# A change to a kernel

A Trainium2 kernel in Tile for eight cores. Each change is traced through the code before it is run; then its result is given, and at the end why.

## The inputs

From the reference program:

~~~python
kernel_name = 'mk_adj_resnorm_d1_adj_128_269211'
_drawn_inputs = setup_float32
def setup_float32(seed: int = 0):
    np.random.seed(seed)
    _w = jnp.asarray
    def _rec_inputs():
        import jax
        import jax.numpy as jnp
        _gk = jax.random.key(0)
        x = -9.806e-05 + 1 * jax.random.normal(jax.random.fold_in(_gk, 1), (8192, 128), jnp.float32)
        _a = jax.random.bernoulli(jax.random.fold_in(_gk, 2), 0.00390625, (8192, 8192))
        _a = jnp.logical_or(_a, jnp.eye(8192, dtype=bool))
        _af = _a.astype(jnp.float32)
        _af = _af * jax.random.uniform(jax.random.fold_in(_gk, 3), (8192, 8192), jnp.float32, 0.05, 1)
        adj = _af
        return x, adj
    x, adj = _rec_inputs()
    def _L0_gnn_setup():
        import jax, jax.numpy as jnp
        import numpy as np
        def _lap_mul(A, x):
            d = 1.0 / jnp.sqrt(jnp.sum(A, axis=-1))
            return d[:, None] * (A @ (d[:, None] * x))
        key = jax.random.key(0)
        k1, k2, k3, k4, k5, k6 = jax.random.split(key, 6)
        N, D_IN, D_OUT = (4096, 128, 128)
        x = jax.random.normal(k1, (N, D_IN), dtype=jnp.float32)
        A = jax.random.uniform(k2, (N, N), dtype=jnp.float32)
        s1 = 1.0 / np.sqrt(D_IN)
        W1 = jax.random.uniform(k3, (D_IN, D_OUT), minval=-s1, maxval=s1, dtype=jnp.float32)
        b1 = jax.random.uniform(k4, (D_OUT,), minval=-s1, maxval=s1, dtype=jnp.float32)
        W2 = jax.random.uniform(k5, (D_IN, D_OUT), minval=-s1, maxval=s1, dtype=jnp.float32)
        b2 = jax.random.uniform(k6, (D_OUT,), minval=-s1, maxval=s1, dtype=jnp.float32)
        return {'x': x, 'A': A, 'W1': W1, 'b1': b1, 'W2': W2, 'b2': b2, 'sigma': 1, 'k': 4}
    _L0_gnn_all = _L0_gnn_setup()
    _L0_gnn_in = {k: v for k, v in _L0_gnn_all.items() if k in ('W1', 'b1', 'W2', 'b2', )}
    del _L0_gnn_all
    return {
        "x": x,
        "adj": adj,
        "L0_gnn_W1": _L0_gnn_in["W1"],
        "L0_gnn_b1": _L0_gnn_in["b1"],
        "L0_gnn_W2": _L0_gnn_in["W2"],
        "L0_gnn_b2": _L0_gnn_in["b2"],
    }
def setup_float32(seed=0):
    import zlib
    import numpy as np
    out = dict(_drawn_inputs(seed))
    spreads = {}
    factors = {}
    for name, (base, spread) in spreads.items():
        noise = np.random.default_rng([zlib.crc32(name.encode()), seed]).standard_normal(out[name].shape)
        drawn = base * np.exp(spread * noise) if base else spread * noise
        out[name] = jnp.asarray(drawn.astype(out[name].dtype))
    for name, factor in factors.items():
        out[name] = (out[name] * factor).astype(out[name].dtype)
    return out
def setup_inputs():
    return {k: jnp.asarray(v).astype(jnp.bfloat16) for k, v in setup_float32(0).items()}
~~~

## The kernel

This version passes the check below. Lines that stand in the diff are not repeated here, as marked.

~~~python
import concourse.bass as bass
import concourse.tile as tile
from concourse import mybir
from concourse.masks import make_identity
F32 = mybir.dt.float32
BF16 = mybir.dt.bfloat16
FP16 = mybir.dt.float16
I32 = mybir.dt.int32
U32 = mybir.dt.uint32
U16 = mybir.dt.uint16
# ... lines 11 to 24 stand in the diff
        inc = cc.remote_dma_broadcast_einops(out, in_, remote_sem=recv, repeat=pattern)
        cc.wait_inc(recv, inc, acquire=[out])
def kernel(tc, ins, outs):
# ... lines 28 to 42 stand in the diff
        nc.vector.memset(ones_bf[:], 1.0)
        ones_f = cp.tile([128, 128], F32, name="ones_f")
        nc.vector.memset(ones_f[:], 1.0)
        neghalf = cp.tile([128, 128], F32, name="neghalf")
        nc.vector.memset(neghalf[:], -0.5)
        zero_bf = cp.tile([128, 512], BF16, name="zero_bf")
        nc.vector.memset(zero_bf[:], 0.0)
        ones_row = cp.tile([128, 128], BF16, name="ones_row")
# ... lines 51 to 279 stand in the diff
~~~

## The check

Each version is built for the chip and then run in the instruction-level simulator with its race detector on. The run must end, and the outputs must be finite and agree with the reference within bounds. A version can fail by a data race, a semaphore race, a deadlock, NaN or inf, wrong values, a read of memory that it has not written, or a refusal by the build. The simulator fills memory that was never written with NaN and refuses most reads of bytes that still belong to an earlier tile. Tile gives a tile its slot at its first write; tiles of one tag take their slots in the order in which the code first writes them, while other ready work may be reordered; a deadlock over slots is found when the kernel is built. The race detector takes semaphore waits and drains, with what follows from them, as order. Queue order serves between TensorE's matmuls and transposes, except in the row-tile case below; on another engine it does not order a compute instruction's write after an earlier compute instruction's read, whatever the distance. It also counts as data races, when nothing orders them, two engines on one PSUM bank and 32-partition quadrant, reads included; two matmuls from different row tiles of one tiling mode into one bank and quadrant; and two Pool instructions in which different Q7 cores both read or both write the same 16 partitions, the cores being counted from each operand's start partition. A wait on an engine's compute instruction covers its earlier compute instructions. Most reads of SBUF or PSUM bytes last written under another tensor's name are refused, padding included.

## Change 1, to the kernel above

~~~diff
--- before.py
+++ after.py
@@ -11,14 +11,15 @@
 ACTF = mybir.ActivationFunctionType
 OP = mybir.AluOpType
 AX = mybir.AxisListType
+ET = mybir.EngineType
 ALL8 = [list(range(8))]
 NT = 8
-NB = 64
+PE_SUM = (3, 6)
+KB = 1024
+A0, B0, C0, D0 = 0, 16 * KB, 32 * KB, 56 * KB
+DSIZE = 14 * KB
 def input_shard_spec():
-    return {
-        "adj": (("core_a", "core_b", "hbm"), None),
-        "x": (("core_a", "core_b", "hbm"), None),
-    }
+    return {"adj": (("core_a", "core_b", "hbm"), None)}
 def _allgather(tc, out, in_, pattern="R p f -> S p R f"):
     with tc.collective(replica_groups=ALL8, shared_outs=[out], sems=1) as cc:
         (recv,) = cc.sems
@@ -28,15 +29,32 @@
     nc = tc.nc
     adj, x = ins["adj"], ins["x"]
     out = outs[0]
-    adj_t = adj.rearrange("(p t) j -> t p j", t=NT)
-    out_v = out.rearrange("(r p t) d -> p r t d", r=8, p=128)
+    adj_v = adj.rearrange("(G c i q) (R g m) -> G c q g i R m", G=4, c=4, i=32, q=2, R=8, g=4, m=256)
+    out_v = out.rearrange("(r g c i q) d -> c g i r (q d)", r=8, g=4, c=4, i=32, q=2)
+    xt_v = x.rearrange("(r g c i q) d -> g c q i r d", r=8, g=4, c=4, i=32, q=2)
     with (
         tc.sbuf_pool(name="const", bufs=1) as cp,
+        tc.sbuf_pool(name="ov", bufs=1) as ov,
         tc.psum_pool(name="ps", bufs=1) as pp,
         tc.tile_pool(name="dram", bufs=1, space=bass.MemoryType.DRAM) as dp,
     ):
         nc.scalar.preload_act_table_set("natural_log_exp_and_others")
-        AT = cp.tile([128, NB, 1024], BF16, name="AT")
+        pid = nc.scalar.partition_id()
+        AT = cp.tile([128, 32, 1024], U32, name="AT")
+        ATb = AT[:].bitcast(BF16).rearrange("p b (i two) -> p b i two", two=2)
+        xown = cp.tile([128, NT, 128], BF16, name="xown")
+        xo = x[bass.ds(pid * 1024, 1024), :].rearrange("(g c i q) d -> g i c (q d)", g=4, c=4, i=32, q=2)
+        for g in range(4):
+            nc.scalar.dma_start(out=xown[32 * g:32 * g + 32].rearrange("p (c q) d -> p c (q d)", q=2), in_=xo[g])
+        W1 = cp.tile([128, 128], BF16, name="W1")
+        W2 = cp.tile([128, 128], BF16, name="W2")
+        b1c = cp.tile([128, 1], BF16, name="b1c")
+        b1f = cp.tile([128, 1], F32, name="b1f")
+        b2r = cp.tile([128, 128], BF16, name="b2r")
+        nc.scalar.dma_start(out=W1[:], in_=ins["L0_gnn_W1"][:, :])
+        nc.scalar.dma_start(out=W2[:], in_=ins["L0_gnn_W2"][:, :])
+        nc.scalar.dma_start(out=b1c[:], in_=ins["L0_gnn_b1"].rearrange("(p o) -> p o", o=1))
+        nc.scalar.dma_start(out=b2r[:], in_=ins["L0_gnn_b2"].rearrange("(o d) -> o d", o=1).to_broadcast([128, 128]))
         ident = cp.tile([128, 128], BF16, name="ident")
         make_identity(nc, ident[:])
         ones_bf = cp.tile([128, 1], BF16, name="ones_bf")
@@ -51,229 +69,287 @@
         nc.vector.memset(ones_row[:], 1.0)
         lnb = cp.tile([128, 1], F32, name="lnb")
         nc.vector.memset(lnb[:], 1e-5)
-        W1 = cp.tile([128, 128], BF16, name="W1")
-        W2 = cp.tile([128, 128], BF16, name="W2")
-        b1c = cp.tile([128, 1], BF16, name="b1c")
-        b1f = cp.tile([128, 1], F32, name="b1f")
-        b2r = cp.tile([128, 128], BF16, name="b2r")
-        xown = cp.tile([128, NT, 128], BF16, name="xown")
-        nc.scalar.dma_start(out=xown[:], in_=x.rearrange("(p t) d -> p t d", t=NT))
-        nc.scalar.dma_start(out=W1[:], in_=ins["L0_gnn_W1"][:, :])
-        nc.scalar.dma_start(out=W2[:], in_=ins["L0_gnn_W2"][:, :])
-        nc.scalar.dma_start(out=b1c[:], in_=ins["L0_gnn_b1"].rearrange("(p o) -> p o", o=1))
-        nc.scalar.dma_start(out=b2r[:], in_=ins["L0_gnn_b2"].rearrange("(o d) -> o d", o=1).to_broadcast([128, 128]))
-        nc.vector.tensor_copy(b1f[:], b1c[:])
+        io128i = cp.tile([128, 128], I32, name="io128i")
+        nc.gpsimd.iota(io128i[:], pattern=[[1, 128]], base=0, channel_multiplier=0)
+        io128 = cp.tile([128, 128], BF16, name="io128")
+        nc.gpsimd.tensor_copy(io128[:], io128i[:])
+        pi = cp.tile([128, 1], I32, name="pi")
+        nc.gpsimd.iota(pi[:], pattern=[[0, 1]], base=0, channel_multiplier=1)
+        pm = cp.tile([128, 1], I32, name="pm")
+        nc.vector.tensor_scalar(pm[:], pi[:], 31, None, op0=OP.bitwise_and)
+        pf = cp.tile([128, 1], F32, name="pf")
+        nc.vector.tensor_copy(pf[:], pm[:])
+        na1 = cp.tile([128, 1], F32, name="na1")
+        na2 = cp.tile([128, 1], F32, name="na2")
+        nc.vector.tensor_scalar(na1[:], pf[:], 1.0, -1.0, op0=OP.is_ge, op1=OP.mult)
+        nc.vector.tensor_scalar(na2[:], pf[:], 2.0, -1.0, op0=OP.is_ge, op1=OP.mult)
+        qb = cp.tile([128, 4, 8], I32, name="qb")
+        for q in range(4):
+            nc.gpsimd.iota(qb[:, q, :], pattern=[[0, 8]], base=(q % 2) * 4096 + 512 * (q // 2), channel_multiplier=0)
         rsum = cp.tile([128, NT], F32, name="rsum")
         zT = cp.tile([128, 1024], BF16, name="zT")
         nbias = cp.tile([128, NT], F32, name="nbias")
+        eps = cp.tile([128, NT], F32, name="eps")
         d2v = cp.tile([128, NT], F32, name="d2v")
+        idx = cp.tile([128, NT, 4], U32, name="idx")
+        Sall = cp.tile([128, NT, 4], F32, name="Sall")
         acc = pp.tile([128, 1024], F32, name="acc")
+        def wk(name):
+            return pp.tile([128, 1024], F32, name=name, tag="wk", bufs=3)
         def zero_acc(a):
             for h in range(2):
                 nc.tensor.matmul(a[:, h * 512:(h + 1) * 512], ones_row[:], zero_bf[:], start=True, stop=False)
         def inv_sqrt(dst, src, bias=0.0):
             nc.scalar.activation(dst, src, ACTF.Ln, bias=bias)
             nc.scalar.activation(dst, dst, ACTF.Exp, scale=-0.5)
-        with (
-            tc.sbuf_pool(name="p1", bufs=1) as p1,
-            tc.sbuf_pool(name="stgp", bufs=8) as stgp,
-            tc.sbuf_pool(name="junkp", bufs=2) as jp,
-        ):
-            dbc = p1.tile([128, 1024], F32, name="dbc")
-            y1 = [p1.tile([128, 8, 128], BF16, name=f"y1_{t}") for t in range(NT)]
+        def a_block(R, s, u, v):
+            return ATb[:, R * 4 + s // 2, u:v, s % 2]
+        zall = [ov.tile([128, 8, 512], BF16, name=f"zall{h}", offset=A0 + 8 * KB * h) for h in range(2)]
+        y1 = [ov.tile([128, 8, 128], BF16, name=f"y1_{t}", offset=B0 + 2 * KB * t) for t in range(NT)]
+        sel = ov.tile([128, 4, 128], F32, name="sel", offset=D0 + 6 * KB)
+        dbc = [ov.tile([128, 512], F32, name=f"dbc{h}", offset=D0 + 2 * KB * h) for h in range(2)]
+        hT = ov.tile([128, 1024], BF16, name="hT", offset=D0 + 4 * KB)
+        nc.gpsimd.memset(sel[:], 0.0)
+        for G in range(4):
+            nc.vector.tensor_scalar(sel[:, G, G * 32:(G + 1) * 32], io128[:, 0:32], pf[:], None, op0=OP.is_equal)
+        def product1(piece, u, v, last=False):
+            for r in range(8):
+                nc.tensor.matmul(acc[:, u:v], y1[piece][:, r, :], a_block(r, piece, u, v), start=False, stop=last and r == 7)
+        def prod_cols(piece, n):
+            product1(piece, 0, min(n * 128, 512))
+            if n > 4:
+                product1(piece, 512, n * 128)
+        with tc.manual_schedule(engines={ET.PE, ET.Activation, ET.DVE}):
             zero_acc(acc)
-            def product(piece, i0, i1, last):
-                for r in range(8):
-                    for c0 in range(i0 * 128, i1 * 128, 512):
-                        c0e = c0
-                        c1 = min(c0 + 512, i1 * 128)
-                        if c0 // 512 != (c1 - 1) // 512:
-                            mid = (c0 // 512 + 1) * 512
-                            rngs = [(c0, mid), (mid, c1)]
-                        else:
-                            rngs = [(c0, c1)]
-                        for (u, v) in rngs:
-                            nc.tensor.matmul(acc[:, u:v], y1[piece][:, r, :], AT[:, r * 8 + piece, u:v],
-                                             start=False, stop=last and r == 7)
+            junk = ov.tile([128, 2048], BF16, name="junk", offset=A0 + 8 * KB)
+            dgs = [None] * NT
+            def dbc_mm(t):
+                dps = wk("dps")
+                nc.tensor.matmul(dps[:, :128], ones_f[:], dgs[t][:], start=True, stop=True)
+                nc.scalar.activation(dbc[t // 4][:, (t % 4) * 128:(t % 4 + 1) * 128], dps[:, :128], ACTF.Copy)
             for t in range(NT):
-                rs = p1.tile([128, 4], F32, name=f"rs{t}")
-                rps = pp.tile([128, 512], F32, name="rps", tag="misc", bufs=1)
-                for c in range(4):
-                    stg = stgp.tile([128, 2048], BF16, name="stg")
-                    nc.sync.dma_start(out=stg[:], in_=adj_t[t, :, c * 2048:(c + 1) * 2048])
-                    tp = pp.tile([128, 16, 128], BF16, name="tp", tag="wk", bufs=2)
-                    sv = stg[:].rearrange("p (r q t) -> p r t q", r=2, t=NT)
-                    for b in range(16):
-                        nc.tensor.transpose(tp[:, b, :], sv[:, b // 8, b % 8, :], ident[:])
-                    nc.vector.tensor_copy(AT[:, c * 16:(c + 1) * 16, t * 128:(t + 1) * 128], tp[:])
-                    if c < 3:
-                        junk = jp.tile([128, 2048], BF16, name="junk")
-                        nc.scalar.activation(junk[:], stg[:], ACTF.Copy, accum_out=rs[:, c:c + 1])
-                    else:
-                        for b in range(16):
-                            nc.tensor.matmul(rps[:, 0:1], AT[:, c * 16 + b, t * 128:(t + 1) * 128], ones_bf[:],
-                                             start=(b == 0), stop=(b == 15))
-                r1 = p1.tile([128, 1], F32, name=f"r1_{t}")
-                nc.vector.tensor_scalar(r1[:], rps[:, 0:1], rs[:, 0:1], rs[:, 1:2], op0=OP.add, op1=OP.add)
-                nc.vector.tensor_add(rsum[:, t:t + 1], r1[:], rs[:, 2:3])
-                dt_ = p1.tile([128, 1], F32, name=f"d_{t}")
-                inv_sqrt(dt_[:], rsum[:, t:t + 1])
-                ysrc = p1.tile([128, 128], BF16, name=f"ysrc{t}")
-                nc.vector.tensor_scalar(ysrc[:], xown[:, t, :], dt_[:], None, op0=OP.mult)
+                part = ov.tile([128, 4], F32, name=f"part{t}", offset=D0 + 8 * KB + 32 * t)
+                for G in range(4):
+                    n = t * 4 + G
+                    stg = ov.tile([128, 2048], BF16, name=f"stg{n}", offset=C0 + 4 * KB * (n % 6))
+                    for g in range(4):
+                        nc.sync.dma_start(out=stg[32 * g:32 * g + 32, :].rearrange("p (r m) -> p r m", r=8),
+                                          in_=adj_v[G, t // 2, t % 2, g])
+                    i0 = t * 128 + G * 32
+                    nc.vector.transpose(AT[:, :, i0:i0 + 32], stg[:].bitcast(U32).rearrange("p (c i) -> p c i", i=32))
+                    if t not in PE_SUM:
+                        nc.scalar.activation(junk[:], stg[:], ACTF.Copy, accum_out=part[:, G:G + 1])
+                for pc in range(t - 1):
+                    product1(pc, t * 128, (t + 1) * 128)
+                rp = wk("rp")
+                if t in PE_SUM:
+                    for b in range(64):
+                        nc.tensor.matmul(rp[:, 0:1], ATb[:, b // 2, t * 128:(t + 1) * 128, b % 2], ones_bf[:],
+                                         start=(b == 0), stop=(b == 63))
+                else:
+                    for G in range(4):
+                        nc.tensor.matmul(rp[:, 0:1], sel[:, G, :], part[:, G:G + 1], start=(G == 0), stop=(G == 3))
+                dt_ = ov.tile([128, 1], F32, name=f"d_{t}", offset=D0 + 8 * KB + 512 + 32 * t)
+                inv_sqrt(dt_[:], rp[:, 0:1])
+                ysrc = ov.tile([128, 128], BF16, name=f"ysrc{t}", offset=D0 + 9 * KB + 256 * (t % 2))
+                nc.scalar.activation(ysrc[:], xown[:, t, :], ACTF.Copy, scale=dt_[:])
                 _allgather(tc, y1[t][:], ysrc[:])
-                dg = p1.tile([128, 128], F32, name=f"dg{t % 2}")
-                nc.vector.tensor_scalar(dg[:], ident[:], dt_[:], None, op0=OP.mult)
-                dps = pp.tile([128, 512], F32, name="dps", tag="misc", bufs=1)
-                nc.tensor.matmul(dps[:, :128], ones_f[:], dg[:], start=True, stop=True)
-                nc.scalar.activation(dbc[:, t * 128:(t + 1) * 128], dps[:, :128], ACTF.Copy)
+                nc.scalar.activation(rsum[:, t:t + 1], rp[:, 0:1], ACTF.Copy)
+                dgs[t] = ov.tile([128, 128], F32, name=f"dg{t}", offset=D0 + 10 * KB + 512 * (t % 3))
+                nc.gpsimd.tensor_scalar(dgs[t][:], ident[:], dt_[:], None, op0=OP.mult)
                 if t > 0:
-                    product(t - 1, 0, t, False)
-                    for pc in range(t):
-                        product(pc, t, t + 1, False)
-            product(NT - 1, 0, NT, True)
-            hT = p1.tile([128, 1024], BF16, name="hT")
+                    dbc_mm(t - 1)
+                    prod_cols(t - 1, t + 1)
+            dbc_mm(NT - 1)
+            for h in range(2):
+                product1(NT - 1, h * 512, (h + 1) * 512, last=True)
+            b1f_done = nc.vector.tensor_copy(b1f[:], b1c[:])
+            augall = [ov.tile([128, 8, 512], BF16, name=f"augall{h}", offset=B0 + 8 * KB * h) for h in range(2)]
             for h in range(2):
                 sl = slice(h * 512, (h + 1) * 512)
-                nc.vector.tensor_mul(hT[:, sl], acc[:, sl], dbc[:, sl])
-                zp = pp.tile([128, 512], F32, name="zp", tag="wk", bufs=2)
-                nc.tensor.matmul(zp[:], W1[:], hT[:, sl], start=True, stop=True)
-                zl = p1.tile([128, 512], F32, name=f"zl{h}")
-                nc.scalar.activation(zl[:], zp[:], ACTF.Identity, bias=b1f[:])
+                nc.vector.tensor_mul(hT[:, sl], acc[:, sl], dbc[h][:])
+                zp = wk("zp")
+                nc.tensor.matmul(zp[:, :512], W1[:], hT[:, sl], start=True, stop=True)
+                zl = ov.tile([128, 512], F32, name=f"zl{h}", offset=D0 + 6 * KB + 2 * KB * h)
+                nc.scalar.activation(zl[:], zp[:, :512], ACTF.Identity, bias=b1f[:])
                 nc.vector.scalar_tensor_tensor(zT[:, sl], zl[:], 0.1, zl[:], op0=OP.mult, op1=OP.max)
-        with (
-            tc.sbuf_pool(name="p2", bufs=1) as p2,
-            tc.sbuf_pool(name="p2b", bufs=2) as p2b,
-        ):
-            kpool = tc.sbuf_pool(name="kpool", bufs=1)
-            p3 = kpool.__enter__()
-            zall = [p3.tile([128, 8, 512], BF16, name=f"zall{h}") for h in range(2)]
-            augall = [p3.tile([128, 8, 512], BF16, name=f"augall{h}") for h in range(2)]
-            pi = p2.tile([128, 1], I32, name="pi")
-            nc.gpsimd.iota(pi[:], pattern=[[0, 1]], base=0, channel_multiplier=1)
-            pm = p2.tile([128, 1], I32, name="pm")
-            nc.vector.tensor_scalar(pm[:], pi[:], 31, None, op0=OP.bitwise_and)
-            pf = p2.tile([128, 1], F32, name="pf")
-            nc.vector.tensor_copy(pf[:], pm[:])
-            na1 = p2.tile([128, 1], F32, name="na1")
-            na2 = p2.tile([128, 1], F32, name="na2")
-            nc.vector.tensor_scalar(na1[:], pf[:], 1.0, -1.0, op0=OP.is_ge, op1=OP.mult)
-            nc.vector.tensor_scalar(na2[:], pf[:], 2.0, -1.0, op0=OP.is_ge, op1=OP.mult)
-            for h in range(2):
-                sl = slice(h * 512, (h + 1) * 512)
                 _allgather(tc, zall[h][:], zT[:, sl])
-                zsq = p2b.tile([128, 512], F32, name="zsq", bufs=1)
-                nc.vector.tensor_mul(zsq[:], zT[:, sl], zT[:, sl])
-                sp = pp.tile([128, 512], F32, name="sp", tag="wk", bufs=2)
-                nc.tensor.matmul(sp[:], neghalf[:], zsq[:], start=True, stop=True)
-                hi = p2b.tile([128, 512], BF16, name="hi", bufs=1)
-                nc.vector.tensor_copy(hi[:], sp[:])
-                u = p2b.tile([128, 512], F32, name="u", bufs=1)
-                nc.vector.scalar_tensor_tensor(u[:], hi[:], na1[:], sp[:], op0=OP.mult, op1=OP.add)
-                mid = p2b.tile([128, 512], BF16, name="mid", bufs=1)
+                zsq = ov.tile([128, 512], F32, name=f"zsq{h}", offset=D0 + 2 * KB * h)
+                nc.scalar.activation(zsq[:], zT[:, sl], ACTF.Square)
+                sp = wk("sp")
+                nc.tensor.matmul(sp[:, :512], neghalf[:], zsq[:], start=True, stop=True)
+                for k in range(4):
+                    nc.tensor.matmul(sp[:, 512 + k:513 + k], zsq[:, k * 128:(k + 1) * 128], ones_f[:, 0:1], start=True, stop=True)
+                hi = ov.tile([128, 512], BF16, name=f"hi{h}", offset=D0 + 10 * KB)
+                nc.scalar.activation(hi[:], sp[:, :512], ACTF.Copy)
+                u = ov.tile([128, 512], F32, name=f"u{h}", offset=D0 + 6 * KB + 2 * KB * h)
+                nc.vector.scalar_tensor_tensor(u[:], hi[:], na1[:], sp[:, :512], op0=OP.mult, op1=OP.add)
+                mid = ov.tile([128, 512], BF16, name=f"mid{h}", offset=D0 + 11 * KB)
                 nc.vector.tensor_copy(mid[:], u[:])
-                aug = p2b.tile([128, 512], BF16, name="aug")
+                aug = ov.tile([128, 512], BF16, name=f"aug{h}", offset=D0 + 12 * KB + KB * h)
                 nc.vector.scalar_tensor_tensor(aug[:], mid[:], na2[:], u[:], op0=OP.mult, op1=OP.add)
                 for g in range(4):
                     _allgather(tc, augall[h][32 * g:32 * g + 3], aug[32 * g:32 * g + 3, :])
-                bp = pp.tile([128, 512], F32, name="bp", tag="misc", bufs=1)
-                for k in range(4):
-                    nc.tensor.matmul(bp[:, k:k + 1], zsq[:, k * 128:(k + 1) * 128], ones_f[:, 0:1], start=True, stop=True)
-                nc.vector.tensor_scalar(nbias[:, 4 * h:4 * h + 4], bp[:, 0:4], -(1.0 + 2.0 ** -19), -(2.0 ** -13), op0=OP.mult, op1=OP.add)
-                if h == 0:
-                    eps = p2.tile([128, NT], F32, name="eps")
-                nc.vector.tensor_scalar(eps[:, 4 * h:4 * h + 4], bp[:, 0:4], -(2.0 ** -19), -(2.0 ** -13) + 1e-10, op0=OP.mult, op1=OP.add)
-            keys = [p3.tile([128, 2048], F32, name=f"key{q}") for q in range(3)]
+                nc.vector.tensor_scalar(nbias[:, 4 * h:4 * h + 4], sp[:, 512:516], -(1.0 + 2.0 ** -19), -(2.0 ** -13), op0=OP.mult, op1=OP.add)
+                nc.vector.tensor_scalar(eps[:, 4 * h:4 * h + 4], sp[:, 512:516], -(2.0 ** -19), -(2.0 ** -13) + 1e-10, op0=OP.mult, op1=OP.add)
+            keys = [ov.tile([128, 2048], F32, name=f"key{q}", offset=C0 + 8 * KB * q) for q in range(3)]
             for q in range(3):
-                nc.gpsimd.iota(keys[q][:].bitcast(I32), pattern=[[1024, 4], [1, 4], [8, 128]], base=0, channel_multiplier=0)
-            qb = p2.tile([128, 4, 8], I32, name="qb")
-            nc.gpsimd.iota(qb[:], pattern=[[0, 4], [0, 8]], base=0, channel_multiplier=0)
-            for q in range(1, 4):
-                nc.gpsimd.iota(qb[:, q, :], pattern=[[0, 8]], base=(q % 2) * 4096 + 4 * (q // 2), channel_multiplier=0)
+                nc.gpsimd.iota(keys[q][:].bitcast(I32), pattern=[[1024, 4], [1, 512]], base=0, channel_multiplier=0)
+            xtab = dp.tile([8, 8, 128, 128], BF16, name="xtab")
+            xtf = xtab[:].rearrange("r s p d -> (r s p) d")
+            for c in range(4):
+                for q in range(2):
+                    for g in range(4):
+                        nc.sync.dma_start(out=xtab[:, 2 * c + q, 32 * g:32 * g + 32, :].rearrange("r p d -> p r d"),
+                                          in_=xt_v[g, c, q])
             acc2 = pp.tile([128, 1024], F32, name="acc")
             zero_acc(acc2)
-            y2tab = dp.tile([8, 128, NT, 128], BF16, name="y2tab")
-            idx = p2.tile([128, NT, 4], U32, name="idx")
-            Sall = p2.tile([128, NT, 4], F32, name="Sall")
-            xb = p2.tile([128, NT, 128], BF16, name="xb")
-            kc = 0
-            for t in range(NT):
-                cand = p2b.tile([128, 32], F32, name="cand")
-                lhs = zT[:, t * 128:(t + 1) * 128]
-                for q in range(4):
-                    h = q // 2
-                    key = keys[kc % 3]
-                    kc += 1
-                    kv = key[:].bitcast(FP16).rearrange("p (n two) -> p n two", two=2)
-                    kps = [pp.tile([128, 2, 512], F32, name="kp", tag="wk", bufs=2) for _ in range(2)]
-                    for s in range(4):
-                        R = (q % 2) * 4 + s
-                        nc.tensor.matmul(kps[s // 2][:, s % 2, :], lhs, zall[h][:, R, :], start=True, stop=False)
-                    for s in range(4):
-                        R = (q % 2) * 4 + s
-                        nc.tensor.matmul(kps[s // 2][:, s % 2, :], ones_row[32 * s:32 * s + 3, :],
-                                         augall[h][32 * s:32 * s + 3, R, :], start=False, stop=True)
-                    for m in range(2):
-                        nc.scalar.activation(kv[:, m * 1024:(m + 1) * 1024, 1], kps[m][:].rearrange("p a b -> p (a b)"),
-                                             ACTF.Identity, scale=2.0, bias=nbias[:, t:t + 1])
-                    nc.vector.max(out=cand[:, q * 8:(q + 1) * 8], in_=key[:])
+            y2 = [None] * NT
+            xg = [[None] * 4 for _ in range(NT)]
+            dead = AT[:, 0:32:4, :].bitcast(BF16)
+            afb = [None] * NT
+            def product2(n, last=False):
+                s, k = n // 4, n % 4
+                for r in (2 * k, 2 * k + 1):
+                    for hh in range(2):
+                        nc.tensor.matmul(acc2[:, hh * 512:(hh + 1) * 512], y2[s][:, r, :],
+                                         a_block(r, s, hh * 512, (hh + 1) * 512), start=False, stop=False)
+            def small(t, cand):
+                o = D0 + 13 * KB
                 nc.vector.tensor_tensor(cand[:].bitcast(I32), cand[:].bitcast(I32), qb[:].rearrange("p a b -> p (a b)"), op=OP.bitwise_or)
-                top = p2b.tile([128, 8], F32, name="top")
+                top = ov.tile([128, 8], F32, name=f"top{t}", offset=o + 256 + 32 * (t % 2))
                 nc.vector.max(out=top[:], in_=cand[:])
                 tv = top[:].bitcast(U16).rearrange("p (n two) -> p n two", two=2)
                 tk = top[:].bitcast(FP16).rearrange("p (n two) -> p n two", two=2)
-                nc.vector.tensor_copy(idx[:, t, :], tv[:, 0:4, 0])
-                dd = p2b.tile([128, 4], F32, name="dd")
+                dd = ov.tile([128, 4], F32, name=f"dd{t}", offset=o + 320 + 32 * (t % 2))
                 nc.vector.tensor_scalar(dd[:], tk[:, 0:4, 1], -1.0, eps[:, t:t + 1], op0=OP.mult, op1=OP.add)
                 nc.vector.tensor_scalar(dd[:], dd[:], 1e-10, 131072.0, op0=OP.max, op1=OP.min)
+                nc.vector.tensor_copy(idx[:, t, :], tv[:, 0:4, 0])
+                ab = ov.tile([128, 2, 4], I32, name=f"ab{t}", offset=o + 448 + 32 * (t % 2))
+                nc.vector.tensor_scalar(ab[:, 0, :], idx[:, t, :].bitcast(I32), 127, None, op0=OP.bitwise_and)
+                nc.vector.tensor_scalar(ab[:, 1, :], idx[:, t, :].bitcast(I32), 7, None, op0=OP.logical_shift_right)
+                afb[t] = ov.tile([128, 2, 4], F32, name=f"afb{t}", offset=o + 512 + 32 * t)
+                nc.gpsimd.tensor_copy(afb[t][:], ab[:])
+                return dd
+            def chain(t, dd):
+                o = D0 + 13 * KB
                 nc.scalar.activation(dd[:], dd[:], ACTF.Ln)
                 nc.scalar.activation(dd[:], dd[:], ACTF.Exp, scale=0.5)
-                S = Sall[:, t, :]
-                ssum = p2b.tile([128, 1], F32, name="ssum")
-                nc.scalar.activation(S, dd[:], ACTF.Exp, scale=-0.5, accum_out=ssum[:])
+                ssum = ov.tile([128, 1], F32, name=f"ssum{t}", offset=o + 384 + 32 * (t % 2))
+                nc.scalar.activation(Sall[:, t, :], dd[:], ACTF.Exp, scale=-0.5, accum_out=ssum[:])
                 nc.scalar.activation(d2v[:, t:t + 1], rsum[:, t:t + 1], ACTF.Ln, bias=ssum[:])
                 nc.scalar.activation(d2v[:, t:t + 1], d2v[:, t:t + 1], ACTF.Exp, scale=-0.5)
-                ysrc = p2b.tile([128, 128], BF16, name="ysrc")
-                nc.vector.tensor_scalar(ysrc[:], xown[:, t, :], d2v[:, t:t + 1], None, op0=OP.mult)
-                y2 = p2b.tile([128, 8, 128], BF16, name="y2")
-                _allgather(tc, y2[:], ysrc[:])
-                nc.sync.dma_start(out=y2tab[:].rearrange("r p t d -> p r t d")[:, :, t, :], in_=y2[:])
-                for r in range(8):
-                    for hh in range(2):
-                        nc.tensor.matmul(acc2[:, hh * 512:(hh + 1) * 512], y2[:, r, :], AT[:, r * 8 + t, hh * 512:(hh + 1) * 512],
-                                         start=False, stop=False)
+                if t == NT - 1:
+                    d2b = cp.tile([128, NT], BF16, name="d2b")
+                    nc.scalar.activation(d2b[:], d2v[:], ACTF.Copy)
+                    _allgather(tc, D[:], d2b[:])
+                ysrc = ov.tile([128, 128], BF16, name=f"ysrc2{t}", offset=D0 + 12 * KB + 256 * (t % 2))
+                nc.scalar.activation(ysrc[:], xown[:, t, :], ACTF.Copy, scale=d2v[:, t:t + 1])
+                y2[t] = ov.tile([128, 8, 128], BF16, name=f"y2_{t}", offset=D0 + 2 * KB * (t % 2))
+                _allgather(tc, y2[t][:], ysrc[:])
+                for k in range(4):
+                    xg[t][k] = ov.tile([128, 128], BF16, name=f"xg{t}{k}", offset=D0 + 4 * KB + 256 * (t * 4 + k))
+                    nc.gpsimd.indirect_dma_start(out=xg[t][k][:], out_offset=None, in_=xtf,
+                                                 in_offset=bass.IndirectOffsetOnAxis(ap=idx[:, t, k:k + 1], axis=0))
+            def onehots(t):
+                oa = dead[:, 3, (t % 4) * 512:(t % 4) * 512 + 512].rearrange("p (k a) -> p k a", a=128)
+                ob = dead[:, 2, t * 256:t * 256 + 256].rearrange("p (k b) -> p k b", b=64)
+                for k in range(4):
+                    nc.gpsimd.tensor_scalar(oa[:, k, :], io128[:], afb[t][:, 0, k:k + 1], None, op0=OP.is_equal)
+                    nc.gpsimd.tensor_scalar(ob[:, k, :], io128[:, 0:64], afb[t][:, 1, k:k + 1], Sall[:, t, k:k + 1],
+                                            op0=OP.is_equal, op1=OP.mult)
+            def ohaT(t):
+                return dead[:, t // 4, (t % 4) * 512:(t % 4) * 512 + 512]
+            def onehot_t(t):
+                oa = dead[:, 3, (t % 4) * 512:(t % 4) * 512 + 512]
+                tp = wk("tp")
+                tb = tp[:].bitcast(BF16)
+                for k in range(4):
+                    nc.tensor.transpose(tb[:, k * 128:(k + 1) * 128], oa[:, k * 128:(k + 1) * 128], ident[:])
+                nc.scalar.activation(ohaT(t), tb[:, 0:512], ACTF.Copy)
+            D = cp.tile([128, 8, NT], BF16, name="D")
+            OH_BUILD = {17: (0, 1), 21: (2, 3), 25: (4, 5), 29: (6,)}
+            OH_T = {19: 0, 20: 1, 23: 2, 24: 3, 27: 4, 28: 5, 31: 6}
+            pend = {}
+            LAG = 8
+            for n in range(32):
+                t, q = n // 4, n % 4
+                if q == 0:
+                    cand = ov.tile([128, 32], F32, name=f"cand{t}", offset=D0 + 13 * KB + 128 * (t % 2))
+                h = q // 2
+                key = keys[n % 3]
+                kv = key[:].bitcast(FP16).rearrange("p (n two) -> p n two", two=2)
+                lhs = zT[:, t * 128:(t + 1) * 128]
+                kps = [wk("kp") for _ in range(2)]
+                for s in range(4):
+                    R = (q % 2) * 4 + s
+                    nc.tensor.matmul(kps[s // 2][:, (s % 2) * 512:(s % 2) * 512 + 512], lhs, zall[h][:, R, :], start=True, stop=False)
+                for s in range(4):
+                    R = (q % 2) * 4 + s
+                    nc.tensor.matmul(kps[s // 2][:, (s % 2) * 512:(s % 2) * 512 + 512], ones_row[32 * s:32 * s + 3, :],
+                                     augall[h][32 * s:32 * s + 3, R, :], start=False, stop=True)
+                if n >= LAG:
+                    product2(n - LAG)
+                for m in range(2):
+                    nc.scalar.activation(kv[:, m * 1024:(m + 1) * 1024, 1], kps[m][:],
+                                         ACTF.Identity, scale=2.0, bias=nbias[:, t:t + 1])
+                nc.vector.max(out=cand[:, q * 8:(q + 1) * 8], in_=key[:])
+                if q == 1 and t > 0:
+                    chain(t - 1, pend.pop(t - 1))
+                for tt in OH_BUILD.get(n, ()):
+                    onehots(tt)
+                if n in OH_T:
+                    onehot_t(OH_T[n])
+                if q == 3:
+                    pend[t] = small(t, cand)
+            chain(NT - 1, pend.pop(NT - 1))
+            onehots(NT - 1)
+            for n in range(32 - LAG, 32 - LAG + 4):
+                product2(n)
+            onehot_t(NT - 1)
+            xb = ov.tile([128, NT, 128], BF16, name="xb", offset=B0)
+            for t in range(NT):
                 nc.gpsimd.tensor_add(xb[:, t, :], xown[:, t, :], b2r[:])
-            kpool.__exit__(None, None, None)
-            opool = tc.sbuf_pool(name="opool", bufs=2)
-            p4 = opool.__enter__()
-            tabf = y2tab[:].rearrange("r p t d -> (r p t) d")
+            w = ov.tile([128, 32], F32, name="w", offset=B0 + 2 * KB)
+            for hf in range(2):
+                gp = wk("gp")
+                for n in range(16):
+                    t, k = 4 * hf + n // 4, n % 4
+                    nc.tensor.matmul(gp[:, n * 64:(n + 1) * 64], ohaT(t)[:, k * 128:(k + 1) * 128],
+                                     D[:].rearrange("p r s -> p (r s)"), start=True, stop=True)
+                tmp = ov.tile([128, 16, 64], F32, name=f"tmp{hf}", offset=A0 + 4 * KB * hf)
+                nc.vector.tensor_mul(tmp[:].rearrange("p n b -> p (n b)"), gp[:], dead[:, 2, hf * 1024:(hf + 1) * 1024])
+                nc.vector.reduce_sum(w[:, 16 * hf:16 * hf + 16], tmp[:], axis=AX.X)
+            for n in range(28, 32):
+                product2(n)
+            h2 = ov.tile([128, 1024], BF16, name="h2", offset=B0 + 3 * KB)
             for t in range(NT):
                 for k in range(4):
-                    xg = p4.tile([128, 128], BF16, name="xg", bufs=4)
-                    nc.gpsimd.indirect_dma_start(out=xg[:], out_offset=None, in_=tabf,
-                                                 in_offset=bass.IndirectOffsetOnAxis(ap=idx[:, t, k:k + 1], axis=0))
-                    dS = p4.tile([128, 128], BF16, name="dS", bufs=4)
-                    nc.vector.tensor_scalar(dS[:], ident[:], Sall[:, t, k:k + 1], None, op0=OP.mult)
-                    nc.tensor.matmul(acc2[:, t * 128:(t + 1) * 128], xg[:], dS[:],
+                    n = 4 * t + k
+                    dS = ov.tile([128, 128], BF16, name=f"dS{n}", offset=A0 + 8 * KB + 256 * n)
+                    nc.vector.tensor_scalar(dS[:], ident[:], w[:, n:n + 1], None, op0=OP.mult)
+                    nc.tensor.matmul(acc2[:, t * 128:(t + 1) * 128], xg[t][k][:], dS[:],
                                      start=False, stop=(k == 3 and t % 4 == 3))
-            h2 = p4.tile([128, 1024], BF16, name="h2")
-            for hh in range(2):
-                nc.vector.tensor_copy(h2[:, hh * 512:(hh + 1) * 512], acc2[:, hh * 512:(hh + 1) * 512])
             for g in range(4):
-                og = p4.tile([128, 2, 128], BF16, name="og")
+                sl = slice(g * 256, g * 256 + 256)
+                nc.scalar.activation(h2[:, sl], acc2[:, sl], ACTF.Copy)
+            for g in range(4):
+                og = ov.tile([128, 2, 128], BF16, name=f"og{g}", offset=B0 + 5 * KB + 512 * g)
+                mv = ov.tile([128, 2, 2], F32, name=f"mv{g}", offset=B0 + 7 * KB + 32 * g)
+                rstd = ov.tile([128, 2], F32, name=f"rstd{g}", offset=B0 + 7 * KB + 256 + 32 * g)
+                op_ = wk("op")
+                rr = [ov.tile([128, 128], F32, name=f"rr{g}{s}", offset=B0 + 8 * KB + 512 * (2 * g + s)) for s in range(2)]
                 for s in range(2):
                     t = 2 * g + s
-                    op_ = pp.tile([128, 512], F32, name="op", tag="wk", bufs=2)
-                    nc.tensor.matmul(op_[:, :128], h2[:, t * 128:(t + 1) * 128], W2[:], start=True, stop=True)
-                    rr = p4.tile([128, 128], F32, name="rr")
-                    nc.vector.scalar_tensor_tensor(rr[:], op_[:, :128], d2v[:, t:t + 1], xb[:, t, :], op0=OP.mult, op1=OP.add)
-                    st = p4.tile([128, 6], F32, name="st")
-                    nc.vector.bn_stats(st[:], rr[:])
-                    mv = p4.tile([128, 2], F32, name="mv")
-                    nc.vector.bn_aggr(mv[:], st[:])
-                    rstd = p4.tile([128, 1], F32, name="rstd")
-                    inv_sqrt(rstd[:], mv[:, 1:2], bias=lnb[:])
-                    nc.vector.tensor_scalar(og[:, s, :], rr[:], mv[:, 0:1], rstd[:], op0=OP.subtract, op1=OP.mult)
-                oall = p4.tile([128, 8, 256], BF16, name="oall")
+                    nc.tensor.matmul(op_[:, s * 128:s * 128 + 128], h2[:, t * 128:(t + 1) * 128], W2[:], start=True, stop=True)
+                    nc.vector.scalar_tensor_tensor(rr[s][:], op_[:, s * 128:s * 128 + 128], d2v[:, t:t + 1], xb[:, t, :], op0=OP.mult, op1=OP.add)
+                    st = ov.tile([128, 6], F32, name=f"st{t}", offset=B0 + 7 * KB + 512 + 32 * t)
+                    nc.vector.bn_stats(st[:], rr[s][:])
+                    nc.vector.bn_aggr(mv[:, s, :], st[:])
+                inv_sqrt(rstd[:], mv[:, :, 1], bias=lnb[:])
+                for s in range(2):
+                    nc.vector.tensor_scalar(og[:, s, :], rr[s][:], mv[:, s, 0:1], rstd[:, s:s + 1], op0=OP.subtract, op1=OP.mult)
+                oall = ov.tile([128, 8, 256], BF16, name=f"oall{g}", offset=C0 + 4 * KB * g)
                 _allgather(tc, oall[:], og[:].rearrange("p a b -> p (a b)"))
-                nc.sync.dma_start(out=out_v[:, :, 2 * g:2 * g + 2, :], in_=oall[:].rearrange("p r (a b) -> p r a b", a=2))
-            opool.__exit__(None, None, None)
+                for gg in range(4):
+                    nc.sync.dma_start(out=out_v[g, gg], in_=oall[32 * gg:32 * gg + 32])
~~~

### Trace

1. The diff, in order.
 - Header: `NB` goes and `PE_SUM`, `KB`, `A0..D0` come. `x` leaves the shard spec.
 - Views: `adj_v`, `out_v`, `xt_v` use a (g c i q) node order.
 - Pools: `ov` places tiles by `offset`. PSUM tag `wk` becomes three tiles of two banks.
 - `AT` becomes U32 [128,32,1024], filled by DVE transposes. `xown` is cut from `x` by `partition_id`.
 - Phase 1: manual order on PE, ACT and DVE; row sums through `sel`/`part`, or PE for t=3,6.
 - Phase 2: zT, zall and augall share one loop; keys get a new index base; `xtab` replaces `y2tab`.
 - Neighbour weights come from one-hots kept in `dead`, part of `AT`.
 - Tail: `gp`, `w`, `dS`, and outputs by `out_v`.

2. Adjacency layout. `stg[32g+i, R*256+m]` holds row G*256+c*64+2i+q, column R*1024+g*256+m. As U32 there are 32 blocks of 32, block b=R*4+m//64. The transpose gives `AT[32g+j, b, t*128+G*32+i]`, whose two halves are columns m=(b%4)*64+2j and the next. `a_block(R,s)` reads block R*4+s//2, half s%2, so partition 32g+j is node R*1024+g*256+(s//2)*64+2j+s%2. `xown` with t=2c+q puts node g*256+c*64+2i+q at partition 32g+i. Contraction sides agree, and output column t*128+32G+i agrees with `xown` too. Each transpose operand is [128,32,32] of four-byte elements in SBUF, and 32x32 blocks are what the Trainium skill's Vector page gives this path.

3. Row sums. For t=0, `part[32g+i,G]` is a partial over column group g. `sel[:,G,G*32+j]` is one where p%32=j, so rp at G*32+j sums four g. For t=3 the PE loop reads all 64 half-blocks, b//2 and b%2. Both fill `rp[:,0:1]`. Unwritten `part3` and `part6` are never read.

4. Product coverage. At t=1, `prod_cols(0,2)` does columns 0..255 of piece 0. At t=4, pieces 0..2 do column block 4, and `prod_cols(3,5)` does 0..511 and 512..639. At t=7, pieces 0..5 do block 7 and piece 6 does all; piece 7 follows with stop. Each pair occurs once, after its transpose. No call crosses a bank.

5. PSUM. `wk` is 4 KiB, two banks, times three is six; `acc` takes two; eight in all. Does the ring stall on itself? Iteration n writes two kp tiles; a `tp` after them takes the slot of the second kp of n-1, whose ACT reader precedes this iteration's ACT work. No cycle. `acc2` shares tag `acc`, and the last read of `acc` is the h=1 `tensor_mul`, earlier.
 The four K=3 matmuls from row tiles 0,32,64,96 write four different banks. Each `sp[:,512+k]` and `gp` matmul is a complete group, so a later start clears bits and keeps data, as the Trainium skill states for PSUM.

6. SBUF space. Const bytes: AT 131072, xown 2048, zT 2048, zero_bf 1024; ones_f, neghalf and io128i 1536; W1, W2, b2r, ident, ones_row and io128 1536; qb, idx, Sall and D 512; fourteen small tiles at 32 bytes 448. The sum is 140224. `ov` ends at 70 KiB, 71680. Total 211904 against about 208 KiB, about 212,800: about 900 bytes remain. It fits on printed tiles; hidden scratch from `make_identity` or bias constants would have to exceed that.

7. Overlaps in `ov`. zall1 lies over junk, whose last write is t=7. augall lies over y1, last read by piece 7. zl0 is over sel; zl1 over part, d_, ysrc. u lies over its own zl after zT is written. hi1 and mid1 reuse hi0 and mid0 after aug0. zsq lies over the dbc half already multiplied. keys reuse stg. xg fills D0+4K..12K, after hT, u, hi, mid. cand sits over aug1 after its gathers. dS ends at exactly A0+16K. In each case the old tile's last access precedes the new write in program order, so releases can be met.

8. y2 slots. `chain(t)` runs at n=4t+5; `y2_{t-2}` is read at n=4t..4t+3. For t=6 that is n=29 against reads at 24..27. `product2` for s starts at n=4s+8, after `chain(s)`. For s=7, `chain(7)` precedes `product2(28)`. Pieces 24..27 run after the loop, so all 32 are covered.

9. `dead` is blocks R*4, holding pieces s=0 and 1 only. Their last `product2` is number 7, issued at n=15; `onehots` starts at n=17. Does `oa` slot reuse lose data? t=4,5 write slots 0,1 at n=25, after transposes at 19 and 20; t=6 writes slot 2 at 29, after 23; t=7 writes after 24. ob uses eight 256-element parts. ohaT uses rows 0 and 1. No alias. The tile is still `AT`, so the dependency and written name hold.

10. Indices. Key low bits are 1024*s+j; `qb` ORs (q%2)*4096+512*(q//2), disjoint since j<512. The result is R*1024+zT column, below 8192, and equals the `xtab` row (r,s,p). idx&127 is p and idx>>7 is r*8+s, matching `D[p,r,s]`. gp then picks d2 of the neighbour, ob supplies S, and w=S*d2. xg is raw x, so xg times diag(w) equals the old S times y2. bf16 roundings of d2 are small.

11. One-hot timing: `afb[5]` is made at n=23, `Sall[5]` by `chain(5)` at n=25 before `onehots(5)`. `D` is created before any call of `chain`. `xb` on Pool waits for augall to be released after n=31; nothing in n=31 needs xb. No cycle appears.

12. Engine rules. Pool compute operands are all SBUF and start at partition 0, so Q7 cores keep their own partitions. DVE instructions take one PSUM tensor at most. Only ACT copies and DVE reads touch PSUM, as fp32, or as bf16 reads of `tp`. The transpose's bf16 runs are even and aligned.

13. `pid` drives `x[bass.ds(pid * 1024, 1024)]` from the ACT queue that owns it. Values are right only if partition id follows the shard order of `adj` and of R in the gather. The mapping is not printed; the natural one closes it.

14. Output: `out_v[g,gg]` is [i,r,(q d)] with c=g, and `oall[32gg+i]` has r and (q d), t=2c+q. It matches. `op_` halves share a bank between PE and DVE; Tile serialises a bank pair.

15. No fault is found. The riskiest access is the write of one-hots into `AT`, closed by `OH_BUILD` beginning at 17 after product 7 at 15. What stays open is about 900 bytes of room, the partition mapping and the manual order's handling of collectives. A pass is forecast.

Verdict before the run: it passes the check (chance of passing: 73 in 100).

### Result

The version passed the check.

## Why change 1 passed

A near version deadlocked:

~~~text
concourse.bass_interp.DeadlockException: Deadlock detected!
Tile zsq0_980 (needed by I-981, InstActivation from kernel.py::179) is waiting for a slot of tag 'offset=57344 bytes=2048 bufs=1 align_bytes=32' of pool 'ov' (bufs=1); live tiles on the bytes of that tag's free slots: dbc_178.
Tile xb_2083 (needed by I-2084, InstTensorTensor from kernel.py::313) is waiting for a slot of tag 'offset=16384 bytes=2048 bufs=1 align_bytes=32' of pool 'ov' (bufs=1); live tiles on the bytes of that tag's free slots: augall0_968.
If tiles on the same bytes must be live at the same time, give one of them other bytes, for example with offset= or a larger ring window.
[cut]
~~~

From that version to this one (the hunks that bear on the fault; 2 others are left out):

~~~diff
--- before.py
+++ after.py
@@ -108,5 +108,5 @@
         y1 = [ov.tile([128, 8, 128], BF16, name=f"y1_{t}", offset=B0 + 2 * KB * t) for t in range(NT)]
         sel = ov.tile([128, 4, 128], F32, name="sel", offset=D0 + 6 * KB)
-        dbc = ov.tile([128, 1024], F32, name="dbc", offset=D0)
+        dbc = [ov.tile([128, 512], F32, name=f"dbc{h}", offset=D0 + 2 * KB * h) for h in range(2)]
         hT = ov.tile([128, 1024], BF16, name="hT", offset=D0 + 4 * KB)
         nc.gpsimd.memset(sel[:], 0.0)
@@ -122,11 +122,10 @@
         with tc.manual_schedule(engines={ET.PE, ET.Activation, ET.DVE}):
             zero_acc(acc)
-            junk = wk("junk")
-            junkb = junk[:].bitcast(BF16)
+            junk = ov.tile([128, 2048], BF16, name="junk", offset=A0 + 8 * KB)
             dgs = [None] * NT
             def dbc_mm(t):
                 dps = wk("dps")
                 nc.tensor.matmul(dps[:, :128], ones_f[:], dgs[t][:], start=True, stop=True)
-                nc.scalar.activation(dbc[:, t * 128:(t + 1) * 128], dps[:, :128], ACTF.Copy)
+                nc.scalar.activation(dbc[t // 4][:, (t % 4) * 128:(t % 4 + 1) * 128], dps[:, :128], ACTF.Copy)
             for t in range(NT):
                 part = ov.tile([128, 4], F32, name=f"part{t}", offset=D0 + 8 * KB + 32 * t)
@@ -169,5 +168,5 @@
             for h in range(2):
                 sl = slice(h * 512, (h + 1) * 512)
-                nc.vector.tensor_mul(hT[:, sl], acc[:, sl], dbc[:, sl])
+                nc.vector.tensor_mul(hT[:, sl], acc[:, sl], dbc[h][:])
                 zp = wk("zp")
                 nc.tensor.matmul(zp[:, :512], W1[:], hT[:, sl], start=True, stop=True)
~~~

The easiest place to break is the reuse of D0 inside the merged `for h in range(2)` loop. There `zsq{h}` takes `offset=D0 + 2 * KB * h`, at h=0 while the other half of `dbc` has still to be multiplied.

In the near version `dbc` was one 4 KiB tile at D0, last read by the h=1 `tensor_mul`. `zsq0` is first written in h=0. It therefore waited for a DVE instruction that comes after the h=0 `u`, and `u` reads `sp`, which the PE makes from `zsq0`. With DVE held in written order by `manual_schedule`, the wait closes on itself.

The message names the pair: `zsq0_980` waits on offset 57344, which is D0, with `dbc_178` live. The `xb_2083` line is likely downstream: `augall0` cannot be released until the score loop's matmuls have read it, and they come after the stall.

Here `dbc` is two 2 KiB tiles. `dbc[0]` has its last read in `nc.vector.tensor_mul(hT[:, sl], acc[:, sl], dbc[h][:])` at h=0, before `zsq0`. `zsq1` likewise follows the read of `dbc[1]`.

The deciding rule is from the message: a tile takes bytes only when no live tile holds them. The order comes from the code. The near version yields no program, so nothing reaches a chip.

The trace in hindsight. The forecast was right. Step 7 decided it with "zsq lies over the dbc half already multiplied".

Step 11 is false in "waits for augall to be released after n=31". `xb` covers 2 KiB at B0, inside `augall0` only. That tile is read for q=0 and 1, last at n=29; the message too names `augall0`.

Step 12 is false in "Only ACT copies and DVE reads touch PSUM": ACT also runs Ln on `rp` and Identity on `zp` and the `kp` tiles.

Step 5 is false for n=20, 24 and 28 in "takes the slot of the second kp of n-1": iteration n-1 also wrote a `tp`, so in a ring of three the new `tp` follows that `tp`. Its ACT reader is earlier too, so there is still no cycle.

The sum of 211904 bytes, the bank counts and the piece counts recount correctly; the room is about 900 bytes, not 1088. Steps 6 and 13 leaned on unprinted scratch and on a guessed partition mapping. The pass settles both in the simulator, along with step 15's doubt about collectives under manual order; the chip is not run.

To carry over. When tiles are overlaid by explicit offsets under a fixed engine order, compare the first write of each new tile with the last use of the whole old tile across every loop trip. If a loop consumes the old tile half by half, each half needs its own tile before a new tile can take its bytes inside that loop ahead of the other half's last read.
